# A change to a kernel

A Trainium2 kernel in raw Bass. Each change is traced through the code before it is run; then its result is given, and at the end why.

## The inputs

From the reference program:

~~~python
kernel_name = 'mk_gnn_ffn_d2_gnn_r16_08acc8'
~~~

The reference program's inputs, by name, type and shape:

~~~text
x: float32 [6250, 256]
src: int32 [100000]
dst: int32 [100000]
edge_weight: float32 [100000]
edge_weight1: float32 [100000, 1]
L0_gnn_W_src: float32 [256, 256]
L0_gnn_W_dst: float32 [256, 256]
L0_gnn_att_src: float32 [4, 64]
L0_gnn_att_dst: float32 [4, 64]
L0_gnn_bias: float32 [256]
L0_gnn_ln_gamma: float32 [256]
L0_gnn_ln_beta: float32 [256]
L0_gnn_prelu_w: float32 [256]
L0_ffn_Wr: float32 [256, 8]
L0_ffn_br: float32 [8]
L0_ffn_ln_g: float32 [8, 256]
L0_ffn_ln_b: float32 [8, 256]
L0_ffn_W1: float32 [8, 256, 1024]
L0_ffn_b1: float32 [8, 1024]
L0_ffn_W2: float32 [8, 1024, 256]
L0_ffn_b2: float32 [8, 256]
L1_gnn_Wn: float32 [3, 256, 256]
L1_gnn_bn: float32 [3, 256]
L1_gnn_Ws: float32 [3, 256, 256]
L1_gnn_bs: float32 [3, 256]
L1_ffn_U_i: float32 [256, 256]
L1_ffn_V_i: float32 [256, 256]
L1_ffn_b_i: float32 [256]
L1_ffn_U_f: float32 [256, 256]
L1_ffn_V_f: float32 [256, 256]
L1_ffn_b_f: float32 [256]
L1_ffn_U_c: float32 [256, 256]
L1_ffn_V_c: float32 [256, 256]
L1_ffn_b_c: float32 [256]
L1_ffn_U_o: float32 [256, 256]
L1_ffn_V_o: float32 [256, 256]
L1_ffn_b_o: float32 [256]
~~~

## The kernel

This version passes the check below. Parts that the changes do not touch are left out, as marked.

~~~python
import concourse.bass as bass
from concourse import mybir
from contextlib import ExitStack
F32 = mybir.dt.float32
F16 = mybir.dt.float16
BF16 = mybir.dt.bfloat16
I32 = mybir.dt.int32
ACT = mybir.ActivationFunctionType
ALU = mybir.AluOpType
AXX = mybir.AxisListType.X
P = 128
LOGP = 7
N = 6250
D = 256
E = 100000
KD = D // P
NB = 50
NP = NB * P
FULL = N // P
TAIL = N - FULL * P
# ... lines 21 to 28 stand in the diff
NEG_SLOPE = 0.2
class Chain:
    def __init__(self, eng, sem):
        self.eng, self.sem, self.base, self.n = eng, sem, 0, 0
# ... lines 33 to 42 left out
class Phase:
    def __init__(self, nc, name):
        self.nc, self.name, self.ctx, self.sems = nc, name, ExitStack(), []
# ... lines 46 to 48 left out
    def __exit__(self, *a):
        if self.sems and a[0] is None:
            with self.nc.Block() as block:
                @block.sync
                def _(sp):
                    for s in self.sems:
                        sp.sem_clear(s)
        return self.ctx.__exit__(*a)
    def sb(self, name, shape, dt=F32):
        return self.ctx.enter_context(self.nc.sbuf_tensor(f"{self.name}_{name}", shape, dt))
    def ps(self, name, shape=(P, 512), dt=F32):
        return self.ctx.enter_context(self.nc.psum_tensor(f"{self.name}_{name}", list(shape), dt))
    def sem(self, name):
        self.sems.append(self.ctx.enter_context(self.nc.semaphore(f"{self.name}_{name}")))
        return self.sems[-1]
    def indirect(self, k, count):
        before = k.indirect_before
# ... lines 66 to 68 left out
        before = k.hops_before
        k.hops_before += 16 * U * rounds
        return k.hops, before
    def block(self):
        return self.nc.Block()
def constants(nc, k):
    with Phase(nc, "const") as ph:
        made = ph.sem("made")
        with ph.block() as block:
            @block.gpsimd
            def _(pool):
# ... lines 80 to 85 left out
                c(nc.gpsimd.memset(k.ones[:], 1.0))
                c(nc.gpsimd.memset(k.onesf[:], 1.0))
# ... lines 88 to 115 stand in the diff
    def __init__(self, nc, ph, src, tag=""):
        self.nc, self.src = nc, src
# ... lines 118 to 142 left out
    def all(self, dve, chain, dst):
# ... lines 144 to 146 left out
                b = i * ROUND + j
                self.apply(dst[:, bass.ds(b, 1), :], b).then_inc(chain.sem, 1)
# ... lines 149 to 155 stand in the diff
        binrow = ph.sb("binrow", [P, NBIN])
        oh = ph.sb("oh", [P, 2, G, NBIN], BF16)
# ... lines 158 to 181 left out
        loaded, step = ph.sem("loaded"), ph.sem("step")
        with ph.block() as block:
            @block.sync
            def _(sp):
                prep.loads(ph, sp, loaded)
            @block.gpsimd
            def _(pool):
                nc.gpsimd.iota(tno[:], [[1, TQ]], base=0, channel_multiplier=TQ, allow_small_or_imprecise_dtypes=True)
                if beside[0] is not None:
                    beside[0](pool)
            @block.vector
            def _(dve):
                ch = Chain(dve, step)
                ch.mark(nc.vector.tensor_copy(binrow[:], k.cols[:, 0:NBIN]))
                ch.mark(nc.vector.memset(zero[:], 0.0))
                prep.compute(ph, dve, ch, loaded, bins, rec)
                ch.mark(nc.vector.memset(fill[:], 0.0))
                if prefill is not None:
                    ch.wait()
                    prefill(ch, fill)
                ch.wait()
# ... lines 203 to 208 left out
                binrow[:].unsqueeze(1).broadcast_to([P, G, NBIN]), ALU.is_equal)
        with ph.block() as block:
# ... lines 211 to 216 stand in the diff
                sp.wait_ge(tb_out, 16)
                if tile_bin is not None:
                    sp.dma_start(tile_bin[0:1, 0:TM], tb_dram[0:TM].unsqueeze(0)).then_inc(tb_out, 16)
                    sp.wait_ge(tb_out, 32)
            @block.gpsimd
            def _(pool):
                if beside[1] is not None:
                    beside[1](pool)
# ... lines 225 to 251 left out
            def _(pe):
                pe.sem_inc(counted, 2)
                nc.tensor.matmul(cnt_ps[:, 0:G * NBIN], k.ones[:], zero[:], start=True, stop=False, skip_group_check=True)
                with pe.Fori(0, NG // 2) as i:
                    for j in range(2):
                        pe.wait_ge(oh_made, i * 2 + j + 1)
                        nc.tensor.matmul(cnt_ps[:, 0:G * NBIN], k.ones[:], flat(oh[:, j]), start=False, stop=False,
                                         skip_group_check=True).then_inc(counted, 1)
# ... lines 260 to 262 left out
        with ph.block() as block:
            @block.gpsimd
            def _(pool):
                if held is not None:
                    held.follow(pool, placed, C // pieces)
                if beside[2] is not None:
                    beside[2](pool)
            @block.vector
            def _(dve):
# ... lines 272 to 305 left out
                dve.wait_ge(placed, pieces)
# ... lines 307 to 323 left out
        if staged is not None:
            kept = ph.sem("kept")
            with ph.block() as block:
                @block.sync
                def _(sp):
                    sp.dma_start(staged[0], place[:]).then_inc(kept, 16)
                    sp.dma_start(staged[1], rec[:]).then_inc(kept, 16)
                    sp.wait_ge(kept, 32)
# ... lines 332 to 334 left out
        sent, before = ph.indirect(k, C // 2)
        with ph.block() as block:
            @block.vector
            def _(dve):
                def fill_ring(c0, j):
                    nc.vector.tensor_copy(ring_place[:, j], place[:, bass.ds(c0, HU)]).then_inc(ringed, 1)
                    nc.vector.tensor_copy(ring_rec[:, j], rec[:, bass.ds(c0, HU), :]).then_inc(ringed, 1)
                fill_ring(0, 0)
                fill_ring(HU, 1)
                with dve.Fori(1, C // (2 * HU)) as i:
                    for j in range(2):
                        dve.wait_ge(sent[j], before + i * (16 * HU))
                        fill_ring((i * 2 + j) * HU, j)
# ... lines 348 to 360 left out
class EdgePrep:
    def __init__(self, nc, key, other, weight):
        self.nc, self.key, self.other, self.weight = nc, key, other, weight
    def loads(self, ph, sp, loaded):
        self.ki, self.oi = ph.sb("ki", [P, EC], I32), ph.sb("oi", [P, EC], I32)
        self.w = ph.sb("w", [P, EC])
        zeroed = self.zeroed = ph.sem("zeroed")
        sp.wait_ge(zeroed, 3)
# ... lines 369 to 373 left out
    def compute(self, ph, dve, ch, loaded, bins, rec):
        nc = self.nc
        nc.vector.memset(self.ki[:], (NB - 1) * P).then_inc(self.zeroed, 1)
        nc.vector.memset(self.oi[:], 0).then_inc(self.zeroed, 1)
        nc.vector.memset(self.w[:], 0.0).then_inc(self.zeroed, 1)
        kl, kb = ph.sb("kl", [P, EC], I32), ph.sb("kb", [P, EC], I32)
        dve.wait_ge(loaded, 64 if self.weight is None else 96)
# ... lines 381 to 388 left out
class EdgeOrder:
    def __init__(self, nc, name, key, other, weight):
        self.nc, self.name, self.key, self.other, self.weight = nc, name, key, other, weight
# ... lines 392 to 398 stand in the diff
            def prefill(ch, fill):
# ... lines 400 to 406 stand in the diff
        with Phase(nc, f"{self.name}l") as ph:
            loaded, zeroed = ph.sem("loaded"), ph.sem("zeroed")
            with ph.block() as block:
                @block.vector
                def _(dve):
                    nc.vector.memset(tile_block[0:1, ET:EROW], 0).then_inc(zeroed, 1)
                    if zero_tail is not None:
                        nc.vector.memset(zero_tail[:, ET:EROW, :], 0.0).then_inc(zeroed, 1)
                @block.sync
                def _(sp):
                    sp.dma_start(SRT[:], self.records.rearrange("(p t) r -> p t r", p=P)).then_inc(loaded, 16)
                    sp.dma_start(tile_block[0:1, 0:ET], self.tb_dram[0:ET].unsqueeze(0)).then_inc(loaded, 16)
                    sp.wait_ge(loaded, 32)
class HeldScatter:
# ... lines 421 to 423 left out
        self.nc, self.order, self.early, self.at = nc, order, early, 0
        self.place, self.rec = ph.sb("place", [P, EC], I32), ph.sb("rec", [P, EC, 4])
        self.turns = ph.sem("turns")
        self.sent, self.before = k.scattered, k.scattered_before
# ... lines 428 to 437 left out
    def piece(self, pool, count):
        end = min(self.at + count, EC)
        for c in range(self.at, end):
            self.one(pool, c)
        self.at = end
# ... lines 443 to 452 left out
class Scatter:
    def __init__(self, nc, k, ph, order, start, cols, HU):
        assert cols % (2 * HU) == 0
        self.nc, self.k, self.order, self.at = nc, k, order, 0
# ... lines 457 to 463 left out
        loaded = ph.sem(f"scatter_loaded{self.name}")
        self.before = k.scattered_before
        with ph.block() as block:
            @block.sync
            def _(sp):
                sp.dma_start(self.place[:], order.places[:, cols]).then_inc(loaded, 16)
                sp.dma_start(self.rec[:], order.recs[:, cols, :]).then_inc(loaded, 16)
                sp.wait_ge(loaded, 32)
    def piece(self, pool, rounds):
# ... lines 473 to 500 left out
def blocks_of(nc, engine, tile_block, n, groups=1):
# ... lines 502 to 504 left out
def propagate(nc, k, hop, table, SRT, tile_block, agg):
    with Phase(nc, f"prop{hop}") as ph:
# ... lines 507 to 510 left out
        S = ph.sb("S", [P, 2, U, P])
        ps = [ph.ps(f"sum{u}") for u in range(U)]
        indexed, prepped, built, mm, added = ph.sem("indexed"), ph.sem("prepped"), ph.sem("built"), ph.sem("mm"), ph.sem("added")
# ... lines 514 to 516 left out
        got, before = ph.gathers(k, QUADS)
        with ph.block() as block:
# ... lines 519 to 549 left out
            def _(pe):
                pe.sem_inc(mm, NS * U)
                with pe.Fori(0, QUADS) as i:
                    for r in range(NS):
                        n = NS * i + r
                        pe.wait_ge(got[r], before + i * (16 * U) + 16 * U)
                        for u in range(U):
                            pe.wait_ge(built, n * U + u + 1)
                            pe.wait_ge(added, n * U + u + 1)
                            nc.tensor.matmul(ps[u][:, 0:D], S[:, r % 2, u, :], G[:, r, u, :], start=True, stop=True).then_inc(mm, 1)
            @block.vector
            def _(dve):
                dve.sem_inc(added, U)
# ... lines 563 to 569 left out
                with dve.Fori(0, QUADS) as i:
                    for r in range(NS):
                        n = NS * i + r
                        blocks = blocks_of(nc, mybir.EngineType.DVE, tile_block, n)
                        for u in range(U):
# ... lines 575 to 577 left out
                            dve.wait_ge(added, U + n * U + u)
                            nc.vector.tensor_tensor(agg[:, bass.ds(b, 1), :], agg[:, bass.ds(b, 1), :],
                                                    ps[u][:, 0:D].unsqueeze(1), ALU.add).then_inc(added, 1)
def load_broadcast(nc, sp, dst, src, sem):
    sp.dma_start(dst, src.unsqueeze(0).broadcast_to([P, src.shape[0]])).then_inc(sem, 16)
def gat_tables(nc, k, X, W_src, W_dst, att_src, att_dst, table, atable, QT, beside):
    W8 = D + 2 * HEADS
    with Phase(nc, "gt") as ph:
# ... lines 586 to 599 left out
        loaded, step = ph.sem("loaded"), ph.sem("step")
        normed = ph.sem("normed")
        trans, copied, prod_s, taken = ph.sem("trans"), ph.sem("copied"), ph.sem("prod"), ph.sem("taken")
        stored, folded = [ph.sem("stored0"), ph.sem("stored1")], ph.sem("folded")
        reduced, shifted, end = ph.sem("reduced"), ph.sem("shifted"), ph.sem("end")
        with ph.block() as block:
            @block.sync
            def _(sp):
# ... lines 608 to 611 left out
                with sp.Fori(0, NB // 2) as i:
                    for j in range(2):
                        sp.wait_ge(taken, 4 * i + 2 * j + 2)
                        sp.dma_start(table[bass.ds((2 * i + j) * P, P), :], hs[:, j]).then_inc(stored[j], 16)
# ... lines 616 to 618 left out
                for j in range(2):
                    sp.wait_ge(stored[j], 16 * NB // 2)
# ... lines 621 to 626 stand in the diff
                    ch(nc.vector.tensor_tensor(prod[:], w, att[:, j].unsqueeze(1).broadcast_to([P, KD, D]), ALU.mult))
                    ch(nc.vector.reduce_sum(W[:, :, D + HEADS * j:D + HEADS * (j + 1)],
# ... lines 629 to 632 left out
                def take(i, j, first=False):
                    dve.wait_ge(prod_s, 2 * i + j + 1)
                    if not first:
                        dve.wait_ge(stored[j], 16 * i)
# ... lines 637 to 652 left out
                nc.vector.tensor_tensor(As[:], A[:, :, 0:HEADS], sh, ALU.add).then_inc(shifted, 1)
                ch(nc.vector.tensor_tensor(QT[:, :, 0:HEADS], A[:, :, HEADS:2 * HEADS], sh, ALU.subtract))
            @block.gpsimd
            def _(pool):
                beside(pool)
                pool.wait_ge(reduced, 1)
                nc.gpsimd.partition_all_reduce(shift[:], mins[:], P, bass.bass_isa.ReduceOp.max).then_inc(reduced, 1)
# ... lines 660 to 695 left out
def gat_max(nc, k, atable, SRT, tile_block, AE, QT):
    with Phase(nc, "gm") as ph:
# ... lines 698 to 702 left out
        S = ph.sb("S", [P, 2, U, P])
# ... lines 704 to 708 left out
        ps = [ph.ps(f"m{u}") for u in range(U)]
        indexed, built, mm, topped, maxed = ph.sem("indexed"), ph.sem("built"), ph.sem("mm"), ph.sem("topped"), ph.sem("maxed")
        zeroed, turns, diags, kept, step = ph.sem("zeroed"), ph.sem("turns"), ph.sem("diags"), ph.sem("kept"), ph.sem("step")
# ... lines 712 to 714 left out
        got, before = ph.gathers(k, QUADS)
        with ph.block() as block:
# ... lines 717 to 738 left out
            def _(pool):
                with pool.Fori(0, QUADS) as i:
                    for r in range(NS):
                        n = NS * i + r
                        pool.wait_ge(indexed, n + 1)
                        pool.sem_inc(turns)
                        for u in range(U):
                            nc.gpsimd.indirect_dma_start(
                                out=AG[:, r, u, :], out_offset=None, in_=atable[:, :],
                                in_offset=bass.IndirectOffsetOnAxis(ap=idx[:, r, u:u + 1], axis=0)).then_inc(got[r], 16)
# ... lines 749 to 765 left out
            def _(dve):
                dve.sem_inc(topped, U)
                nc.vector.memset(MX[:], 0.0).then_inc(zeroed, 1)
                dve.wait_ge(zeroed, 1)
# ... lines 770 to 801 left out
                dve.wait_ge(maxed, ET)
                ch = Chain(dve, step)
# ... lines 804 to 810 stand in the diff
        G = room[:].rearrange("p b d -> p (b d)")[:, 0:NS * U * D].rearrange("p (s u d) -> p s u d", s=NS, u=U)
        idx = ph.sb("idx", [P, NS, U], I32)
        S = ph.sb("S", [P, NS, U, P])
# ... lines 814 to 824 left out
        psT = [ph.ps(f"T{j}") for j in range(2)]
        psQ = [ph.ps(f"Q{j}") for j in range(2)]
        psO = [ph.ps(f"O{j}") for j in range(NO)]
        indexed, built, mm, added = ph.sem("indexed"), ph.sem("built"), ph.sem("mm"), ph.sem("added")
        zeroed, turns, trans, tcopied = ph.sem("zeroed"), ph.sem("turns"), ph.sem("trans"), ph.sem("tcopied")
# ... lines 830 to 836 stand in the diff
            @block.scalar
            def _(act):
                def index(n, r):
                    nc.scalar.copy(idx[:, r], SRT[:, bass.ds(n * U, U), 0]).then_inc(indexed, 1)
                def take_turned(n):
                    for j, (a, z) in enumerate(((0, NT), (NT, U))):
# ... lines 843 to 860 left out
            def _(pool):
                with pool.Fori(0, QUADS) as i:
                    for r in range(NS):
                        n = NS * i + r
                        pool.wait_ge(indexed, n + 1)
                        pool.sem_inc(turns)
                        for u in range(U):
                            nc.gpsimd.indirect_dma_start(
                                out=G[:, r, u, :], out_offset=None, in_=table[:, :],
                                in_offset=bass.IndirectOffsetOnAxis(ap=idx[:, r, u:u + 1], axis=0)).then_inc(got[r], 16)
            @block.tensor
            def _(pe):
# ... lines 873 to 886 left out
                def product(n, r, hf, u):
                    pe.wait_ge(msgs, n * NPART + part_of[u] + 1)
                    if u >= NO:
                        pe.wait_ge(added, n * U + u - NO + 1)
# ... lines 891 to 907 left out
            def _(dve):
# ... lines 909 to 943 left out
                with dve.Fori(0, QUADS) as i:
                    for r in range(NS):
# ... lines 946 to 953 left out
                        def add(u):
                            b = blocks[hf * U + u]
                            dve.wait_ge(mm, n * U + u + 1)
                            dve.wait_ge(added, n * U + u) if u or r else None
                            a = acc[:, bass.ds(b, 1), :, :].rearrange("p a h c -> p a (h c)")
                            nc.vector.tensor_tensor(a, a, psO[u % NO][:, 0:HEADS * HW].unsqueeze(1), ALU.add).then_inc(added, 1)
# ... lines 960 to 966 left out
                        add(0)
                        message(2)
                        add(1)
                        add(2)
                        add(3)
                        build(n + 2, (r + 2) % NS)
                        whole()
                        add(4)
                        plus()
# ... lines 976 to 981 stand in the diff
    with Phase(nc, "gf") as ph:
# ... lines 983 to 985 left out
        loaded, step, made = ph.sem("loaded"), ph.sem("step"), ph.sem("made")
        returned = ph.sem("returned")
        norm = RowNorm(nc, ph, XL)
        row = lambda j: vec[:, j].unsqueeze(1).broadcast_to([P, NB, D])
        with ph.block() as block:
            @block.sync
            def _(sp):
                for j, v in enumerate((bias, gamma, beta, prelu)):
                    load_broadcast(nc, sp, vec[:, j, :], v, loaded)
                sp.dma_start(X[:, 0:LENT, :], x[0:LENT * P, :].rearrange("(b p) d -> p b d", p=P)).then_inc(returned, 16)
            @block.gpsimd
            def _(pool):
                beside(pool)
            @block.scalar
            def _(act):
                norm.root(act)
            @block.vector
            def _(dve):
# ... lines 1004 to 1011 left out
                ch(nc.vector.tensor_tensor(XL[:], XL[:], row(0), ALU.add))
                norm.all(dve, ch, XL)
                ch(nc.vector.tensor_tensor(XL[:], XL[:], row(1), ALU.mult))
                ch(nc.vector.tensor_tensor(XL[:], XL[:], row(2), ALU.add))
                neg = acc[:].rearrange("p b h c -> p (b h c)")[:, 0:NB * D].rearrange("p (b d) -> p b d", b=NB)
                ch(nc.vector.scalar_tensor_tensor(neg, XL[:], 0.0, row(3), ALU.min, ALU.mult))
                ch(nc.vector.scalar_tensor_tensor(XL[:], XL[:], 0.0, neg, ALU.max, ALU.add))
                dve.wait_ge(returned, 16)
                ch(nc.vector.tensor_tensor(X[:], X[:], XL[:], ALU.add))
def gat_layer(nc, k, x, X, src, dst, W_src, W_dst, att_src, att_dst, bias, gamma, beta, prelu, later):
    table = nc.dram_tensor("gat_table", [NP, D], F32, kind="Internal").ap()
    atable = nc.dram_tensor("gat_atable", [NP, HEADS], F32, kind="Internal").ap()
    order = EdgeOrder(nc, "sd", dst, src, None)
# ... lines 1025 to 1035 stand in the diff
                    scatter.piece(pool, EC)
                    scatter.close(pool)
        acc = ph.sb("acc", [P, NB, HEADS, HW])
        with Phase(nc, "edges") as pe:
            SRT, tbk, AE = pe.sb("SRT", [P, EROW, 4]), pe.sb("tbk", [1, EROW], I32), pe.sb("AE", [P, EROW, HEADS])
            order.load(SRT, tbk, zero_tail=AE)
            gat_max(nc, k, atable, SRT, tbk, AE, QT)
            gat_sum(nc, k, table, SRT, tbk, AE, QT, acc, X)
        with Phase(nc, "sc2") as ps:
            scatter = Scatter(nc, k, ps, later, 0, WITH_FINISH, 6)
            gat_finish(nc, k, x, X, acc, bias, gamma, beta, prelu, lambda pool: scatter.piece(pool, scatter.rounds))
            with ps.block() as block:
                @block.gpsimd
                def _(pool):
                    scatter.close(pool)
# ... lines 1051 to 1060 left out
TILE_HU = 5
RING = 6
assert MT % RING == 0
WITH_FINISH = 84
WITH_ROUTE = EC - WITH_FINISH - TILE_HU * MT
# ... lines 1066 to 1078 left out
def moe_route(nc, k, X, Wr, br, table, expert, weight, beside):
    with Phase(nc, "mr") as ph:
# ... lines 1081 to 1094 left out
        loaded, step = ph.sem("loaded"), ph.sem("step")
        ready, trans, copied, prods, taken = ph.sem("ready"), ph.sem("trans"), ph.sem("copied"), ph.sem("prods"), ph.sem("taken")
        centred, exped, tabled, stored = ph.sem("centred"), ph.sem("exped"), ph.sem("tabled"), ph.sem("stored")
        with ph.block() as block:
            @block.sync
            def _(sp):
                sp.dma_start(W[:], Wr.rearrange("(k p) n -> p k n", p=P)).then_inc(loaded, 16)
                sp.dma_start(b1[:], br.unsqueeze(0)).then_inc(loaded, 16)
                sp.wait_ge(tabled, 1)
                sp.dma_start(table.rearrange("(b p) d -> p b d", p=P), XT1[:]).then_inc(stored, 16)
                sp.wait_ge(stored, 16)
            @block.gpsimd
            def _(pool):
                beside(pool)
# ... lines 1109 to 1156 left out
            def _(act):
                norm.root(act)
                with act.Fori(0, NB // 2) as i:
                    for j in range(2):
                        act.wait_ge(trans, 2 * i + j + 1)
                        nc.scalar.copy(xT[:, j], psT[j][:, 0:D].rearrange("p (c n) -> p c n", c=KD)).then_inc(copied, 1)
                norm2.root(act)
                act.wait_ge(centred, 1)
                nc.scalar.activation(Pr[:], L[:], ACT.Exp).then_inc(exped, 1)
# ... lines 1166 to 1179 left out
def moe_experts(nc, k, table, slots, tile_bin, tb_dram, ln_g, ln_b, W1, b1, W2, b2, Y, later):
    with Phase(nc, "me") as ph:
# ... lines 1182 to 1189 left out
        psX = ph.ps("X")
# ... lines 1191 to 1193 left out
        loaded, step, small = ph.sem("loaded"), ph.sem("step"), ph.sem("small")
# ... lines 1195 to 1259 left out
                def _(pe):
                    pe.wait_ge(ready, 1)
                    pe.wait_ge(loaded, 32 * NE)
                    for n in range(NHB):
                        for e in range(NE):
                            for c in range(KD):
                                last = nc.tensor.matmul(psH[n][0:NE, :], bsel[:, e, c], W1s[:, e, c, n * BANK:(n + 1) * BANK],
                                                        start=(e == 0 and c == 0), stop=(e == NE - 1 and c == KD - 1))
                    last.then_inc(biased, 1)
# ... lines 1269 to 1273 left out
        places, recs = ph.sb("places", [P, RING, TILE_HU], I32), ph.sb("recs", [P, RING, TILE_HU, 4])
# ... lines 1275 to 1278 left out
        got, before = ph.indirect(k, MT // 2)
# ... lines 1280 to 1283 left out
        R = MT // 2
        with ph.block() as block:
# ... lines 1286 to 1317 left out
            def _(pool):
# ... lines 1319 to 1323 left out
                def scatter(i, r):
# ... lines 1325 to 1425 left out
            def _(sp):
# ... lines 1427 to 1430 left out
                def store(t, r):
# ... lines 1432 to 1444 left out
def moe_combine(nc, k, X, Y, where, weight):
    with Phase(nc, "mc") as ph:
# ... lines 1447 to 1449 left out
        prepped, turns, weighed, first, added = ph.sem("prepped"), ph.sem("turns"), ph.sem("weighed"), ph.sem("first"), ph.sem("added")
        got, before = ph.indirect(k, NB // 2 * TOPK)
        with ph.block() as block:
            @block.scalar
            def _(act):
                def prep(b, j, first=False):
                    if not first:
                        act.wait_ge(weighed, 2 * b - 2)
                    nc.scalar.copy(idx[:, j], where[:, :, bass.ds(b, 1)].rearrange("p k a -> p (k a)")).then_inc(prepped, 1)
                prep(0, 0, True)
                prep(1, 1, True)
                with act.Fori(1, NB // 2) as i:
                    prep(2 * i, 0)
                    prep(2 * i + 1, 1)
            @block.gpsimd
            def _(pool):
                with pool.Fori(0, NB // 2) as i:
                    for j in range(2):
                        pool.wait_ge(prepped, 2 * i + j + 1)
                        pool.sem_inc(turns)
                        for c in range(TOPK):
                            nc.gpsimd.indirect_dma_start(out=G[:, j, c], out_offset=None, in_=Y[:, :],
                                                         in_offset=bass.IndirectOffsetOnAxis(ap=idx[:, j, c:c + 1], axis=0)).then_inc(got[j], 16)
# ... lines 1473 to 1484 left out
def moe_layer(nc, k, X, Wr, br, ln_g, ln_b, W1, b1, W2, b2, later):
# ... lines 1486 to 1488 left out
    with Phase(nc, "moe") as ph:
# ... lines 1490 to 1493 left out
        with Phase(nc, "mob") as pb:
            scatter = Scatter(nc, k, pb, later, WITH_FINISH, WITH_ROUTE, 8)
# ... lines 1496 to 1500 left out
            loaded = pb.sem("loaded")
            with pb.block() as block:
                @block.sync
                def _(sp):
                    sp.dma_start(slots[:], records.rearrange("(p t) r -> p (t r)", p=P)).then_inc(loaded, 16)
                    sp.wait_ge(loaded, 16)
                @block.gpsimd
                def _(pool):
                    scatter.close(pool)
# ... lines 1510 to 1512 left out
def hop_transform(nc, k, hop, X, agg, table, WnT, WsT, bn, bs):
    first_hop, last_hop = hop == 0, hop == HOPS - 1
    PAIRS = NB // 2
    with Phase(nc, f"ht{hop}") as ph:
# ... lines 1517 to 1526 left out
        loaded, step, biased = ph.sem("loaded"), ph.sem("step"), ph.sem("biased")
        split, exped, ready, trans, copied = ph.sem("split"), ph.sem("exped"), ph.sem("ready"), ph.sem("trans"), ph.sem("copied")
        prods, kept, tabled = ph.sem("prods"), ph.sem("kept"), ph.sem("tabled")
        stored = [ph.sem(f"stored{j}") for j in range(2)]
        with ph.block() as block:
            @block.sync
            def _(sp):
                sp.dma_start(Wn[:], WnT[hop].rearrange("(k p) n -> p k n", p=P)).then_inc(loaded, 16)
                sp.dma_start(Ws[:], WsT[hop].rearrange("(k p) n -> p k n", p=P)).then_inc(loaded, 16)
                load_broadcast(nc, sp, b[:, 0], bn[hop], loaded)
                load_broadcast(nc, sp, b[:, 1], bs[hop], loaded)
                for i in range(PAIRS):
                    sp.wait_ge(tabled, 2 * i + 2)
                    sp.dma_start(table[2 * i * P:(2 * i + 2) * P, :].rearrange("(b p) d -> p b d", p=P), T[:, i % 2]).then_inc(stored[i % 2], 16)
                for j in range(2):
                    sp.wait_ge(stored[j], 16 * len(range(j, PAIRS, 2)))
            @block.vector
            def _(dve):
# ... lines 1545 to 1548 left out
                def rows(i):
# ... lines 1550 to 1554 left out
                    else:
                        dve.wait_ge(exped, i + 1)
                        nc.vector.scalar_tensor_tensor(xs[:, i % 2], ex[:, i % 2], -1.0, agg[:, 2 * i:2 * i + 2],
                                                       ALU.add, ALU.max).then_inc(ready, 2)
                def keep(n):
                    dve.wait_ge(prods, n + 1)
                    if last_hop:
                        nc.vector.tensor_tensor(X[:, n], X[:, n], psS[n % 2][:, 0:D], ALU.add).then_inc(kept, 1)
                    else:
                        nc.vector.tensor_tensor(agg[:, n], psS[n % 2][:, 0:D], b[:, 0], ALU.add).then_inc(kept, 1)
# ... lines 1565 to 1568 left out
                nc.vector.tensor_tensor(b[:, 0], b[:, 0], b[:, 1], ALU.add).then_inc(biased, 1)
# ... lines 1570 to 1575 left out
                if last_hop:
                    nc.vector.tensor_tensor(X[:], X[:], b[:, 0].unsqueeze(1).broadcast_to([P, NB, D]), ALU.add).then_inc(biased, 1)
# ... lines 1578 to 1587 left out
            def _(act):
# ... lines 1589 to 1600 left out
                def entry(n):
                    i = n // 2
                    act.wait_ge(prods, n + 1)
                    if n % 2 == 0 and i >= 2:
                        act.wait_ge(stored[i % 2], 16 * (i // 2))
# ... lines 1606 to 1641 left out
def gnn_layer(nc, k, X, order, WnT, bn, WsT, bs):
    table = nc.dram_tensor("hop_table", [NP, D], F32, kind="Internal").ap()
    with Phase(nc, "gnn") as ph:
        agg = ph.sb("agg", [P, NB, D])
        SRT, tbk = ph.sb("SRT", [P, EROW, 4]), ph.sb("tbk", [1, EROW], I32)
        order.load(SRT, tbk)
        for hop in range(HOPS):
            hop_transform(nc, k, hop, X, agg, table, WnT, WsT, bn, bs)
# ... lines 1650 to 1656 stand in the diff
GATES = "igo"
M6 = len(GATES) * KD
ROWS = [g + str(m) for g in GATES for m in range(KD)]
PLACE = {"i0": (0, 0), "g0": (0, 1), "i1": (1, 0), "g1": (1, 1), "o0": (2, 0), "o1": (3, 0)}
BANKS = 4
def terms(rows, parts, q):
    return [(row, part, q) for row in rows.split() for part in parts.split()]
ORDER = (terms("i0 g0 i1 g1", "11 21", 0) + terms("i0 g0", "11 21", 1) + terms("i0 g0", "12", 0) + terms("i1", "11", 1)
         + terms("i0 g0", "12", 1) + terms("i1", "21", 1) + terms("g1", "11 21", 1)
# ... lines 1666 to 1672 stand in the diff
        HT = ph.sb("HT", [P, NP, KD])
        U1, U2 = (ph.sb(n, [P, KD, M6, P], F16) for n in ("U1", "U2"))
        V1, V2 = (ph.sb(n, [P, KD, M6, P], F16) for n in ("V1", "V2"))
        b1, b2 = (ph.sb(n, [1, M6, P], F16) for n in ("b1", "b2"))
        ones = ph.sb("ones", [1, HALF], F16)
# ... lines 1678 to 1681 left out
        none = ph.sb("none", [P, KD * HALF])
# ... lines 1683 to 1685 left out
        with Phase(nc, "lp") as pp:
            Us, Vs = (pp.sb(n, [P, KD, M6, P]) for n in ("U", "V"))
# ... lines 1688 to 1699 left out
            with pp.block() as block:
                @block.sync
                def _(sp):
                    sp.dma_start(Us[:], U.rearrange("(k p) (m c) -> p k m c", k=KD, c=P)).then_inc(loaded, 16)
                    sp.dma_start(Vs[:], V.rearrange("(k p) (m c) -> p k m c", k=KD, c=P)).then_inc(loaded, 16)
                    sp.dma_start(brow[:], b.rearrange("(a m c) -> a m c", a=1, c=P)).then_inc(loaded, 16)
                @block.vector
                def _(dve):
# ... lines 1708 to 1720 left out
                    for j in range(2):
                        dve.wait_ge(trans, FULL + j - 1)
                        norm.apply(xs[:, j], FULL + j).then_inc(normed, 1)
# ... lines 1724 to 1759 left out
                def _(pool):
                    nc.gpsimd.memset(HT[:, N:NP, :], 0.0)
                    nc.gpsimd.memset(ones[:], 1.0)
                    nc.gpsimd.memset(none[:], 0.0)
                    pool.wait_ge(reduced, 1)
                    nc.gpsimd.partition_all_reduce(top[:], big[:, 1:2], P, bass.bass_isa.ReduceOp.max).then_inc(reduced, 1)
# ... lines 1766 to 1796 left out
        with Phase(nc, "lr") as pr:
# ... lines 1798 to 1805 left out
            def place(hf, bank, col, count):
                if bank < KD:
                    return ZI[bank][:, hf * KD * HALF + col:hf * KD * HALF + col + count]
                return ZO[hf][bank - KD][:, col:col + count]
            with pr.block() as block:
                @block.gpsimd
                def _(pool):
                    pool.sem_inc(kept, 2)
                    with pool.Fori(0, N // RECENT) as i:
                        for hf in range(2):
                            pool.wait_ge(h_made, i * RECENT + HALF * (hf + 1))
                            nc.gpsimd.tensor_copy(HT[:, bass.ds(i * RECENT + hf * HALF, HALF), :],
                                                  h[:, hf * HALF:(hf + 1) * HALF, :]).then_inc(kept, 1)
                @block.tensor
                def _(pe):
# ... lines 1821 to 1826 stand in the diff
                        m = ROWS.index(row)
                        if t is not None and bank < KD:
                            pe.wait_ge(gates[bank], t + 1)
                        o = place(hf, bank, 0, KD * HALF).rearrange("p (t m) -> p t m", m=KD)[:, :, col]
                        opens = kk == 0 and part == "1" and col == 0 and (t is None or bank >= KD)
                        if kk == 0:
                            w, x = (b1 if part == "1" else b2)[:, m, :], ones[:]
                        else:
                            w = (U2 if part == "21" else U1)[:, kk - 1, m, :]
                            x = (XT2 if part == "12" else XT1)[:, kk - 1, bass.ds(t0, HALF)]
                        nc.tensor.matmul(o, w, x, start=opens, stop=False, skip_group_check=True)
                    for a in range(len(AHEAD)):
                        ahead(a, 0, 0)
                    with pe.Fori(0, N // BODY) as i:
                        for s in range(BODY):
                            half = s // HALF
# ... lines 1843 to 1849 stand in the diff
                                col += s % HALF * KD
                                hx, made = (h2, h2_made[q]) if part == "12" else (h1, h1_made[q])
                                if (part == "12", q) not in waited:
                                    pe.wait_ge(made, i * BODY + s + 1)
                                    waited.append((part == "12", q))
                                ends = all(PLACE[r][0] != bank for r, _, _ in ORDER[n + 1:])
                                mm = nc.tensor.matmul(place(hf, bank, col, 1), (V2 if part == "21" else V1)[:, q, ROWS.index(row), :],
# ... lines 1857 to 1859 left out
                            for a in range(s % HALF * PER, min(len(AHEAD), (s % HALF + 1) * PER)):
                                ahead(a, i * BODY + HALF * (half + 1), 1 - hf, i * BODY + s)
                @block.scalar
                def _(act):
# ... lines 1864 to 1866 left out
                    with act.Fori(0, N // BODY) as i:
                        for s in range(BODY):
# ... lines 1869 to 1877 left out
                            if s % HALF < KD:
                                m = s % HALF
                                nc.scalar.copy(place(1 - hf, m, 0, KD * HALF), none[:]).then_inc(cleared[m], 1)
                @block.vector
                def _(dve):
# ... lines 1883 to 1888 left out
                    with dve.Fori(0, N // BODY) as i:
                        for s in range(BODY):
                            t, e, r = i * BODY + s, s % 2, s % RECENT
                            for m in range(KD):
# ... lines 1893 to 1895 left out
                                nc.vector.tensor_tensor_scan(c[m][:, 0:2], tg[:, e, m, :], one_hc[:, m, :], 1.0, ALU.mult, ALU.add).then_inc(cell[m], 1)
                            if s % HALF == 0:
                                dve.wait_ge(kept, i * (BODY // HALF) + s // HALF + 1)
# ... lines 1899 to 1907 left out
                            nc.vector.tensor_tensor(one_hc[:, 1, 1:2], h[:, r, 1:2], c[1][:, 1:2], ALU.mult).then_inc(hc_made, 1)
        with Phase(nc, "lf") as pf:
# ... lines 1910 to 1916 stand in the diff
                        if not first:
                            act.wait_ge(trans, n - 1)
# ... lines 1919 to 1925 left out
                def _(pe):
                    def turn(n, j, first=False):
                        pe.wait_ge(ringed, n + 1)
                        if not first:
                            pe.wait_ge(added, n - 1)
# ... lines 1931 to 1939 left out
                def _(dve):
                    with dve.Fori(0, NB // 2) as i:
                        for j in range(2):
                            dve.wait_ge(trans, 2 * i + j + 1)
                            nc.vector.tensor_tensor(X[:, bass.ds(2 * i + j, 1)], X[:, bass.ds(2 * i + j, 1)],
                                                    psT[j][:, 0:D].unsqueeze(1), ALU.add).then_inc(added, 1)
class Constants:
    def __init__(self, nc, ph):
# ... lines 1948 to 1952 left out
        self.before = ph.sb("before", [P, P], BF16)
        self.indirect = [ph.ctx.enter_context(nc.semaphore(f"indirect{j}")) for j in range(2)]
# ... lines 1955 to 1960 stand in the diff
def build(nc, x, src, dst, edge_weight, gat_W_src, gat_W_dst, gat_att_src, gat_att_dst, gat_bias, gat_gamma, gat_beta,
          gat_prelu, moe_Wr, moe_br, moe_g, moe_b, moe_W1, moe_b1, moe_W2, moe_b2, gnn_WnT, gnn_bn, gnn_WsT, gnn_bs,
          lstm_U, lstm_V, lstm_b, out):
# ... lines 1964 to 1976 stand in the diff
    from concourse.bass_utils import run_bass_kernel_spmd
# ... lines 1978 to 1985 left out
    for part in ("U", "V", "b"):
# ... lines 1987 to 1994 left out
~~~

## The check

Each version is built for the chip and then run in the instruction-level simulator with its race detector on. The run must end, and the outputs must be finite and agree with the reference within bounds. A version can fail by a data race, a semaphore race, a deadlock, NaN or inf, wrong values, a read of memory that it has not written, or a refusal by the build. The simulator fills memory that was never written with NaN and refuses most reads of bytes that still belong to an earlier tile.

## Change 1, to the kernel above

~~~diff
--- before.py
+++ after.py
@@ -21,8 +21,8 @@
 LN_EPS = 1e-5
 EC = 784
 ELAST = E - (P - 1) * EC
-U = 7
-ET = 840
+U = 8
+ET = 832
 EROW = ET + 4 * U
 HEADS = 4
 HD = D // HEADS
@@ -88,28 +88,9 @@
                 c(nc.gpsimd.memset(k.before[:], 1.0))
                 c(nc.gpsimd.affine_select(out=k.before[:], in_=k.before[:], compare_op=ALU.is_gt, fill=0.0,
                                           base=0, pattern=[[1, P]], channel_multiplier=-1))
-def load_rows(nc, x, X):
-    with Phase(nc, "load") as ph:
-        zeroed, loaded = ph.sem("zeroed"), ph.sem("loaded")
-        with ph.block() as block:
-            @block.vector
-            def _(dve):
-                nc.vector.memset(X[:, FULL:NB, :], 0.0).then_inc(zeroed, 1)
-            @block.sync
-            def _(sp):
-                sp.dma_start(X[:, 0:FULL, :], x[0:FULL * P, :].rearrange("(b p) d -> p b d", p=P)).then_inc(loaded, 16)
-                sp.wait_ge(zeroed, 1)
-                sp.dma_start(X[0:TAIL, FULL, :], x[FULL * P:N, :]).then_inc(loaded, 16)
-                sp.wait_ge(loaded, 32)
-def store_rows(nc, X, out):
-    with Phase(nc, "store") as ph:
-        stored = ph.sem("stored")
-        with ph.block() as block:
-            @block.sync
-            def _(sp):
-                sp.dma_start(out[0:FULL * P, :].rearrange("(b p) d -> p b d", p=P), X[:, 0:FULL, :]).then_inc(stored, 16)
-                sp.dma_start(out[FULL * P:N, :], X[0:TAIL, FULL, :]).then_inc(stored, 16)
-                sp.wait_ge(stored, 32)
+def load_rows(nc, k, x, X, sp):
+    sp.dma_start(X[:, 0:FULL, :], x[0:FULL * P, :].rearrange("(b p) d -> p b d", p=P)).then_inc(k.rows_loaded, 16)
+    sp.dma_start(X[0:TAIL, FULL, :], x[FULL * P:N, :]).then_inc(k.rows_loaded, 16)
 ROUND = 10
 assert NB % ROUND == 0
 class RowNorm:
@@ -149,7 +130,7 @@
         chain.n += NB
         chain.wait()
 def sort_items(nc, k, name, bins, prep, C, G, NBIN, TM, TROW, HU, RW, records, pos_out=None, tile_bin=None, prefill=None,
-               staged=None, beside=(None, None, None), held=None, pieces=1):
+               staged=None, beside=(None, None, None), held=None, pieces=1, also=None):
     NG = C // G
     with Phase(nc, name) as ph:
         rec = held.rec if held is not None else ph.sb("rec", [P, C, RW])
@@ -211,6 +192,8 @@
             @block.sync
             def _(sp):
                 sp.dma_start(records.rearrange("(p t) r -> p t r", p=P), fill[:]).then_inc(filled, 16)
+                if also is not None:
+                    also(sp)
                 sp.wait_ge(filled, 16)
                 sp.wait_ge(step3, 1)
                 sp.dma_start(tb_dram.rearrange("(p q) -> p q", p=P), tbi[:]).then_inc(tb_out, 16)
@@ -392,7 +375,7 @@
         self.records = nc.dram_tensor(f"{name}_records", [P * EROW, 4], F32, kind="Internal").ap()
         self.places = nc.dram_tensor(f"{name}_places", [P, EC], I32, kind="Internal").ap()
         self.recs = nc.dram_tensor(f"{name}_recs", [P, EC, 4], F32, kind="Internal").ap()
-    def plan(self, k, beside=(None, None, None), held=None):
+    def plan(self, k, beside=(None, None, None), held=None, also=None):
         G = 8
         with Phase(self.nc, f"{self.name}b") as ph:
             bins = ph.sb("bins", [P, EC + G])
@@ -400,7 +383,7 @@
                 ch(self.nc.vector.memset(fill[:, :, 1], -1.0))
             self.tb_dram = sort_items(self.nc, k, self.name, bins, EdgePrep(self.nc, self.key, self.other, self.weight),
                                       EC, G, NB, ET, EROW, 8, 4, self.records, prefill=prefill,
-                                      staged=(self.places, self.recs), beside=beside, held=held,
+                                      staged=(self.places, self.recs), beside=beside, held=held, also=also,
                                       pieces=1 if held is None else held.PIECES)
     def load(self, SRT, tile_block, zero_tail=None):
         nc = self.nc
@@ -621,6 +604,7 @@
             @block.vector
             def _(dve):
                 ch = Chain(dve, step)
+                dve.wait_ge(k.rows_loaded, 32)
                 norm.stats(dve, ch)
                 dve.wait_ge(loaded, 64)
                 for j, w in ((0, W[:, :, 0:D]), (1, Wd[:])):
@@ -804,7 +788,7 @@
                 ch(nc.vector.tensor_tensor(lk[:], MX[:], QT[:, :, 0:HEADS], ALU.add))
                 ch(nc.vector.scalar_tensor_tensor(QT[:, :, HEADS:2 * HEADS], lk[:], NEG_SLOPE, lk[:], ALU.mult, ALU.max))
 HW = HD + 1
-LENT = 28
+LENT = 32
 def gat_sum(nc, k, table, SRT, tile_block, AE, QT, acc, room):
     with Phase(nc, "gs") as ph:
         NS = 4
@@ -830,7 +814,7 @@
         asked, logits, weighed, msgs = ph.sem("asked"), ph.sem("logits"), ph.sem("weighed"), ph.sem("msgs")
         QUADS = ET // (NS * U)
         got, before = ph.gathers(k, QUADS)
-        PARTS = ((0, 2), (2, 4), (4, 7))
+        PARTS = ((0, 2), (2, 4), (4, 8))
         part_of = [next(j for j, (a, z) in enumerate(PARTS) if a <= u < z) for u in range(U)]
         NPART = len(PARTS)
         with ph.block() as block:
@@ -976,6 +960,7 @@
                         add(5)
                         leaky()
                         add(6)
+                        add(7)
                         minus()
                         guard()
 def gat_finish(nc, k, x, X, acc, bias, gamma, beta, prelu, beside):
@@ -1025,11 +1010,11 @@
     with Phase(nc, "gat") as ph:
         QT = ph.sb("QT", [P, NB, 2 * HEADS])
         with Phase(nc, "sc") as ps:
-            scatter = HeldScatter(nc, k, ps, order, 176)
-            order.plan(k, held=scatter)
+            scatter = HeldScatter(nc, k, ps, order, 192)
+            order.plan(k, held=scatter, also=lambda sp: load_rows(nc, k, x, X, sp))
             gat_tables(nc, k, X, W_src, W_dst, att_src, att_dst, table, atable, QT, lambda pool: scatter.piece(pool, 232))
             later.plan(k, (lambda pool: scatter.piece(pool, 40), lambda pool: scatter.piece(pool, 72),
-                           lambda pool: scatter.piece(pool, 208)))
+                           lambda pool: scatter.piece(pool, 228)))
             with ps.block() as block:
                 @block.gpsimd
                 def _(pool):
@@ -1650,7 +1635,7 @@
             propagate(nc, k, hop, table, SRT, tbk, X if hop == HOPS - 1 else agg)
 HALF = 125
 RECENT = 2 * HALF
-BODY = 10 * HALF
+BODY = 2 * HALF
 assert N % BODY == 0 and BODY % RECENT == 0
 FP16_TOP = 14
 TAILS = [(FULL * P, min(P, TAIL + HALF))] + ([(FULL * P + P, TAIL + HALF - P)] if TAIL + HALF > P else [])
@@ -1666,7 +1651,7 @@
          + [t for q in range(KD) for t in terms("i1 g1", "12", q)]
          + [t for row in ("o0", "o1") for q in range(KD) for t in terms(row, "11 21 12", q)])
 assert len(ORDER) == len(set(ORDER)) == 3 * KD * M6
-def lstm_layer(nc, k, X, U, V, b):
+def lstm_layer(nc, k, X, U, V, b, out):
     with Phase(nc, "ls") as ph:
         XT1 = ph.sb("XT1", [P, KD, N + HALF], F16)
         XT2 = ph.sb("XT2", [P, KD, N + HALF], F16)
@@ -1821,6 +1806,7 @@
                     AHEAD = [(row, kk, part) for row in ("o0", "o1", "i0", "g0", "i1", "g1") for kk in range(KD + 1)
                              for part in (("1", "2") if kk == 0 else ("11", "21", "12"))]
                     PER = -(-len(AHEAD) // HALF)
+                    CLEARED_BY = [next(a for a, (row, _, _) in enumerate(AHEAD) if PLACE[row][0] == m) // PER * PER for m in range(KD)]
                     def ahead(a, t0, hf, t=None):
                         row, kk, part = AHEAD[a]
                         bank, col = PLACE[row]
@@ -1843,7 +1829,7 @@
                             hf, prev = half % 2, (s - 1) % RECENT
                             waited = []
                             for m in range(KD):
-                                if s % HALF == m + 1:
+                                if s % HALF * PER == CLEARED_BY[m]:
                                     pe.wait_ge(cleared[m], i * (BODY // HALF) + half + 1)
                             for n, (row, part, q) in enumerate(ORDER):
                                 bank, col = PLACE[row]
@@ -1910,7 +1896,17 @@
             hs = pf.sb("hs", [P, 2, KD, P])
             psT = [pf.ps(f"T{j}") for j in range(2)]
             ringed, trans, added = pf.sem("ringed"), pf.sem("trans"), pf.sem("added")
+            stored = pf.sem("stored")
             with pf.block() as block:
+                @block.sync
+                def _(sp):
+                    cuts = (0, 10, 20, 30, 40, FULL)
+                    for a, z in zip(cuts, cuts[1:]):
+                        sp.wait_ge(added, z)
+                        sp.dma_start(out[a * P:z * P, :].rearrange("(b p) d -> p b d", p=P), X[:, a:z, :]).then_inc(stored, 16)
+                    sp.wait_ge(added, FULL + 1)
+                    sp.dma_start(out[FULL * P:N, :], X[0:TAIL, FULL, :]).then_inc(stored, 16)
+                    sp.wait_ge(stored, 16 * len(cuts))
                 @block.scalar
                 def _(act):
                     def ring(n, j, first=False):
@@ -1955,6 +1951,7 @@
         self.indirect_before = 0
         self.hops = [ph.ctx.enter_context(nc.semaphore(f"hops{j}")) for j in range(4)]
         self.hops_before = 0
+        self.rows_loaded = ph.ctx.enter_context(nc.semaphore("rows_loaded"))
         self.scattered = [ph.ctx.enter_context(nc.semaphore(f"scattered{j}")) for j in range(2)]
         self.scattered_before = 0
         constants(nc, self)
@@ -1964,13 +1961,15 @@
     with Phase(nc, "all") as ph:
         k = Constants(nc, ph)
         X = ph.sb("X", [P, NB, D])
-        load_rows(nc, x, X)
+        with ph.block() as block:
+            @block.vector
+            def _(dve):
+                nc.vector.memset(X[:, FULL:NB, :], 0.0)
         order = EdgeOrder(nc, "ss", src, dst, edge_weight)
         gat_layer(nc, k, x, X, src, dst, gat_W_src, gat_W_dst, gat_att_src, gat_att_dst, gat_bias, gat_gamma, gat_beta, gat_prelu, order)
         moe_layer(nc, k, X, moe_Wr, moe_br, moe_g, moe_b, moe_W1, moe_b1, moe_W2, moe_b2, order)
         gnn_layer(nc, k, X, order, gnn_WnT, gnn_bn, gnn_WsT, gnn_bs)
-        lstm_layer(nc, k, X, lstm_U, lstm_V, lstm_b)
-        store_rows(nc, X, out)
+        lstm_layer(nc, k, X, lstm_U, lstm_V, lstm_b, out)
 def kernel(**inputs):
     import numpy as np
     import concourse.bacc as bacc
~~~

### Trace

1. The diff, in order.
 - Constants: `U` 7 to 8, `ET` 840 to 832, so `EROW` goes from 868 to 864.
 - `load_rows` becomes two DMAs on `k.rows_loaded`. `store_rows` goes.
 - `sort_items` and `plan` gain `also`, which is called on SP after the `fill` DMA.
 - `gat_tables`: DVE waits `rows_loaded` 32.
 - `LENT` 28 to 32, last part (4, 8), `add(7)` added.
 - `HeldScatter` 176 to 192, last piece 208 to 228.
 - `BODY` 1250 to 250.
 - PE's wait on `cleared[m]` moves from step m+1 to `CLEARED_BY[m]`.
 - Phase `lf` stores `X` to `out` on SP, counted by `added`.
 - `build` zeroes blocks 48 and 49 of `X` in its own block.

2. Tile count. Each partition has 784 items, padding included, so 128·784 = 100352 items make 784 full tiles. Fifty blocks can each add part of a tile, about 25 in total for random keys, giving about 809. The worst possible total is 832, which would need every block to leave part of a tile over. Random inputs stay below 832. QUADS = 832/32 = 26 exactly. A lookahead to n+2 at n = 103 ends at column 106·8 = 848, below 864.

3. PSUM. `propagate` prints eight tensors `sum{u}` of [P, 512] fp32, 2 KiB each, which is all 8 banks. `gat_max` prints `m{u}`, also 8. `gat_sum` has psT 2, psQ 2 and psO `NO`, where NO and NT are left out and not keyed to U in the diff. Eight 128-column transposes need two banks of 512. No ninth bank is printed.

4. `gat_sum` borrows `X` for G: 4·8·256 = 8192 elements, which is 32 blocks of 256. `gat_finish` reloads `X[:, 0:LENT]` with LENT 32, and 32·128 = 4096 rows lie inside x. The borrowed blocks match the restored ones.

5. Could `add(7)` leave PE waiting for ever? Product u waits `msgs` of its part, and for u ≥ NO it waits `added >= n*U + u - NO + 1`. If NO is 4, product 7 needs add(3) of that tile group, and DVE issues add(3) before add(7). Message part 2 covers 4 to 7 and is issued before add(1). add(7) waits mm n·8+8, PE's last product of that n. At n = 0 those are 4 and 8, at n = 50 they are 404 and 408, and at n = 103 they are 828 and 832. No cycle shows in the printed lines.

6. Space. S in `gat_sum` grows from 14336 to 16384 bytes per partition. The record buffers shrink slightly. Messages and other U-sized buffers are left out, so the total cannot be formed. The large printed buffers (X 51200, acc 52000, QT 1600, SRT 13824, tbk 3456, AE 13824, S 16384) come to 152288 bytes, well below about 212992.

7. `propagate` counters. DVE pre-increments `added` by 8. PE's wait n·8+u+1 asks for the add of tile group n-1, bank u. At n = 0 the pre-increment gives 8. At n = 103 the last wait is 832, and DVE's pre-increment and adds of the earlier tile groups supply 8 + 103·8. `hops` advances 16·8·26 = 3328 per call from the same U and rounds. It closes by arithmetic.

8. Is the `X` memset finished before SP writes `X[0:TAIL, FULL, :]`? The memset sits alone in its block. The DMA is issued in a later block of `sort_items`. `EdgeOrder.load` likewise shows `zeroed` increments with no waiter in the printed block before the Phase exit clears them, and the iota of `tno` carries no increment either. The block boundary is what orders such producers. The DMA adds 16+16 and DVE waits 32, the full sum, before `norm.stats`. No printed line touches X between. The lines of PE and ACT in `gat_tables` are left out. The semaphore is never cleared and serves once.

9. Scatter pieces: 192+232+40+72+228 = 764, and `piece(pool, EC)` is clipped by `min(self.at + count, EC)` to the last 20. `follow` is left out, so its handling of 192 is not visible. 192 is a multiple of 16, as 176 was.

10. Stores in `lf`. Cuts are 0, 10, 20, 30, 40, 48. SP waits `added` 10, 20, up to 48, and DVE increments once per block in order. The tail waits 49, which is block 48. That is six DMAs and `16 * len(cuts)` = 96. No later DVE add touches a stored block.

11. LSTM loop: 6250/250 = 25 trips of two halves. `cleared` waits become i·2+half+1, and ACT clears once per half. `s % RECENT` is unchanged.

12. CLEARED_BY. Each row has 2+3+3 = 8 entries, 48 in all, PER = ceil(48/125) = 1. i0 starts at a = 16 and i1 at 32. So PE now waits for `cleared[0]` at step 16 and `cleared[1]` at step 32 of a half. `ahead(16)` is the first write into the cleared columns, so the data order holds: clear, wait, then accumulate.

13. Does the old wait at step m+1 protect anything else? `place(hf, bank, ...)` for bank < KD returns `ZI[bank]` at column hf·250. Both halves of one gate bank therefore share one tensor of at most 500 fp32 columns, one 2 KiB bank. ACT's `nc.scalar.copy(place(1 - hf, m, 0, KD * HALF), none[:])` writes 250 columns of the bank in which PE accumulates the current half.

14. Run s = 0, hf = 0. PE fills i0 and g0 in ZI[0] columns 0 and 1, and ACT presumably reads them in the omitted lines. ACT then ends the step with a copy of zeros into ZI[0] columns 250 to 499. PE's step 1 needs `h1_made[0]`. The copy is the last ACT instruction of the step, and its only printed signal is `cleared[0]`. Before the change PE took `cleared[0] >= 1` at s = 1, ahead of its next ZI[0] matmul. Now, at s = 1, it waits only for h and writes ZI[0] columns 2 and 3 while nothing orders the copy.

15. Could h order it? h of step 0 depends on ACT work issued before the copy, not on the copy. ACT being in order makes the earlier activations finish first and says nothing to PE about the later copy. The copy is long: the Trainium skill's PSUM-side figure of 172 + FD cycles gives about 350 ns for 250 elements, while the remaining h work and the first matmul are short. Overlap is likely. For m = 1 the same occurs with ZI[1] at s = 2, since the wait now comes at 32.

16. Do disjoint columns save it? The Trainium skill's page on PSUM says a TensorE write and a ScalarE write in one bank and quadrant collide even at disjoint columns, and asks for semaphores by bank. The kernel follows that elsewhere. `ahead` waits `gates[bank]` only for bank < KD, where halves share a bank, and skips it for ZO, which has a tensor per half. That wait comes after the step's own matmuls and only from a = 16, so it does not cover steps 1 and 2.

17. Weighing. Counts, the borrowed room, loads and stores close. What remains is the unordered pair of ACT's clear of `ZI[m]` and PE's matmuls of step m+1 in that same bank, met at the start of the LSTM. The left-out ACT and PE lines could hold another order, but the printed ones show none. The forecast is a PSUM bank conflict reported as a data race.

Verdict before the run: it fails with a data race (chance of passing: 35 in 100).

### Result

The version failed with a data race.

~~~text
PsumBankConflict: PSUM bank conflict (core 0): PE WRITE(lr_ZI0) and the earlier Activation WRITE(lr_ZI0) both use PSUM bank 0, partitions 0-31, and nothing orders them: the earlier instruction is Activation instruction #5118 and engine PE is only synchronized with Activation instructions through #5115.
Prior Instruction I-29616 : ACT TensorCopy out=[dt.float32@lr_ZI0_set+250:[[512, 128], [1, 250]]] in=[dt.float32@ls_none_set:[[250, 128], [1, 250]]]  update:S[lr_cleared0]++1
Current Instruction I-18937 :  PE Matmult wait:S[lr_h1_0]>=R[PE_tmp_18934] out=[dt.float32@lr_ZI0_set+2:[[512, 128], [1, 1]]] in=[dt.float16@ls_h1_set+1:[[1000, 128], [1, 1]], dt.float16@ls_V1_set:[[1536, 128], [1, 128]]] start_tensor_calc=False stop_tensor_calc=False tile_size=(128, 128) tile_position=(0, 0) 
~~~

## Trying a fix

Step 14 found this fault. I-29616, ACT's #5118, is its copy at `lr_ZI0_set+250`. I-18937 is its step-1 matmul at `+2`, waiting on `lr_h1_0`. PE knows ACT only through #5115. The old step-(m+1) wait must return for both gate banks.

~~~diff
--- before.py
+++ after.py
@@ -1807,5 +1807,4 @@
                              for part in (("1", "2") if kk == 0 else ("11", "21", "12"))]
                     PER = -(-len(AHEAD) // HALF)
-                    CLEARED_BY = [next(a for a, (row, _, _) in enumerate(AHEAD) if PLACE[row][0] == m) // PER * PER for m in range(KD)]
                     def ahead(a, t0, hf, t=None):
                         row, kk, part = AHEAD[a]
@@ -1830,5 +1829,5 @@
                             waited = []
                             for m in range(KD):
-                                if s % HALF * PER == CLEARED_BY[m]:
+                                if s % HALF == m + 1:
                                     pe.wait_ge(cleared[m], i * (BODY // HALF) + half + 1)
                             for n, (row, part, q) in enumerate(ORDER):
~~~

PE again takes `cleared[0]` before the matmuls of step 1 and `cleared[1]` before those of step 2, so each clear ends before PE returns to its bank. The counts stay i·2+half+1, up to 50, and ACT reaches each clear without needing a later PE step. The new stores in `lf` have not run yet; their waits of 10 to 49 and total of 96 close. Numeric bounds and left-out lines remain the risk. Chance of passing: 91 in 100.

The patched version passed the check.

The run confirms that the restored waits and the `lf` stores pass; the patched version was not run on a chip. The patch cures the fault and gives up the later wait at steps 16 and 32. "must return" is too strong: a wait just before step m+1's first `ZI[m]` matmul would also order the pair. That ACT reaches each clear without a later PE step was a guess at left-out lines.

## Why change 1 failed

The deciding rule is on the Trainium skill's PSUM page: two engines may not access one bank and quadrant at once, even at disjoint columns. Before the change, the wait at `s % HALF == m + 1` ordered each clear before the next step's matmuls. The page reports TensorE-against-ScalarE writes at disjoint columns raising `PSUM_COLLISION`, on one host, with colliding ScalarE writes mostly dropped. A chip would be harmed when the two overlap in time (not run).

The trace in hindsight. The trace's forecast was right, and steps 13, 14 and 16 decided it. Step 15's "about 350 ns" uses the PSUM→SBUF column, while `none` lies in SBUF and the output in PSUM, so the duration is an estimate. Its claim about what h depends on rested on left-out lines; the synchronization point in the message settles that nothing PE had waited for covered the copy. Step 13 gives the `ZI` tensor at most 500 columns; the message's row step of 512 shows a whole bank, of which the two halves use 500. Step 2 assumed a random spread of keys, step 3 guessed the transpose banks, step 5 assumed NO is 4, and step 9 could not see `follow`. The patched version keeps those parts and the `BODY` of 250, and it passed, so none of them fails this check's inputs.

To carry over. When a semaphore wait is moved later to the first use of the bytes it guards, check whether the waiting engine touches the same PSUM bank in between, since two engines' accesses to PSUM must be ordered by bank and quadrant and not by column.
